# A change to a kernel

A Trainium2 kernel in Tile. Each change is traced through the code before it is run; then its result is given, and at the end why.

## The inputs

From the reference program:

~~~python
kernel_name = 'mk_conv_seq_d2_conv_nhwc96_6575f0'
~~~

The reference program's inputs, by name, type and shape:

~~~text
x: float32 [4, 128, 96, 96]
L0_conv_g_w: float32 [64, 128]
L0_conv_g_b: float32 [64]
L0_conv_theta_w: float32 [64, 128]
L0_conv_theta_b: float32 [64]
L0_conv_phi_w: float32 [64, 128]
L0_conv_phi_b: float32 [64]
L0_conv_W_w: float32 [128, 64]
L0_conv_W_b: float32 [128]
L0_conv_bn_gamma: float32 [128]
L0_conv_bn_beta: float32 [128]
L0_conv_bn_mean: float32 [128]
L0_conv_bn_var: float32 [128]
L1_conv_g_w: float32 [64, 128]
L1_conv_g_b: float32 [64]
L1_conv_theta_w: float32 [64, 128]
L1_conv_theta_b: float32 [64]
L1_conv_phi_w: float32 [64, 128]
L1_conv_phi_b: float32 [64]
L1_conv_W_w: float32 [128, 64]
L1_conv_W_b: float32 [128]
L1_conv_bn_gamma: float32 [128]
L1_conv_bn_beta: float32 [128]
L1_conv_bn_mean: float32 [128]
L1_conv_bn_var: float32 [128]
~~~

## The kernel

This version passes the check below.

~~~python
from contextlib import ExitStack
import concourse.bass as bass
import concourse.tile as tile
from concourse import mybir
from concourse.bass import ts
from concourse.masks import make_identity
from concourse._compat import with_exitstack
F32 = mybir.dt.float32
I32 = mybir.dt.int32
AF = mybir.ActivationFunctionType
ALU = mybir.AluOpType
AX = mybir.AxisListType
PSUM = bass.MemoryType.PSUM
P = 128
B, C, CI, H, W = 4, 128, 64, 96, 96
HW = H * W
NK = (H // 2) * (W // 2)
QT = 512
NQ = HW // QT
KT = 128
NKT = NK // KT
GT = 6
CC = 4 * W
MC = 384
NMC = NK // MC
BN_EPS = 1e-5
PARAMS = ["g_w", "g_b", "theta_w", "theta_b", "phi_w", "phi_b", "W_w", "W_b",
          "bn_gamma", "bn_beta", "bn_mean", "bn_var"]
PT = 2 * QT
NP = HW // PT
KB = 2
NB = NKT // KB
J_VISIT, J_NORMALISE, J_PROJECT = 0, (3, 5), (5, 7)
CHUNKS = 6
EXPS = 7
FIRST_GT = 3
WARM = (5, 3)
ORDER = ((0, 0), (1, 0), (0, 1), (2, 0), (1, 1), (3, 0), (2, 1), (3, 1))
SHIFT = 35.0
SUM_MIN, SUM_MAX = 1e-20, 1e30
@with_exitstack
def shifted_blocks(ctx: ExitStack, tc: tile.TileContext, x: bass.AP, layers, out: bass.AP, flag):
    nc = tc.nc
    const = ctx.enter_context(tc.tile_pool(name="const", bufs=1))
    prep = ctx.enter_context(tc.tile_pool(name="prep", bufs=1))
    xp = ctx.enter_context(tc.tile_pool(name="xp", bufs=3))
    kvp = ctx.enter_context(tc.tile_pool(name="kvp", bufs=2))
    work = ctx.enter_context(tc.tile_pool(name="work", bufs=2))
    ps_sc = ctx.enter_context(tc.tile_pool(name="ps_sc", bufs=2, space=PSUM))
    ps_av = ctx.enter_context(tc.tile_pool(name="ps_av", bufs=1, space=PSUM))
    ps_misc = ctx.enter_context(tc.tile_pool(name="ps_misc", bufs=2, space=PSUM))
    engines = {mybir.EngineType.PE, mybir.EngineType.DVE, mybir.EngineType.Activation,
               mybir.EngineType.SP}
    ctx.enter_context(tc.manual_schedule(engines=engines))
    ident = const.tile([P, P], F32, name="ident")
    make_identity(nc, ident)
    eps = const.tile([P, 1], F32, name="eps")
    nc.vector.memset(eps, BN_EPS)
    nshift = const.tile([P, 1], F32, name="nshift")
    nc.vector.memset(nshift, -SHIFT)
    ones = const.tile([P, CI], F32, name="ones")
    nc.vector.memset(ones, 1.0)
    dens = const.tile([P, len(ORDER) * NP], F32, name="dens")
    recs = const.tile([P, len(ORDER) * NP], F32, name="recs")
    for t in (dens, recs):
        nc.vector.memset(t, 0.0)
    def load_x(b, n=6):
        xt = xp.tile([C, HW], F32, tag="x", name=f"x_{b}")
        src = x[b].rearrange("c h w -> c (h w)")
        for i in range(n):
            nc.sync.dma_start(out=xt[:, ts(i, HW // n)], in_=src[:, ts(i, HW // n)])
        return xt
    def as_row(src):
        return src.rearrange("(o c) -> o c", o=1)
    def transposed(src, rows, cols, name, twice=False):
        ps = ps_misc.tile([P, QT], F32, tag="misc", name=f"{name}_ps")
        nc.tensor.transpose(ps[:cols, :rows], src, ident[:rows, :rows])
        t = const.tile([2 * cols if twice else cols, rows], F32, name=name)
        nc.vector.tensor_copy(t[:cols, :], ps[:cols, :rows])
        if twice:
            nc.vector.tensor_copy(t[cols:, :], ps[:cols, :rows])
        return t
    class Layer:
        def __init__(self, l, p):
            self.l, self.p, self.col = l, p, {}
        def load_gphi(self, engines):
            self.gphi_nat = prep.tile([2 * CI, C], F32, name=f"gphi_nat_{self.l}")
            for i, key in enumerate(("g", "phi")):
                engines[i].dma_start(out=self.gphi_nat[ts(i, CI), :], in_=self.p[f"{key}_w"])
        def load_theta(self, engine):
            self.theta_nat = prep.tile([CI, C], F32, name=f"theta_nat_{self.l}")
            engine.dma_start(out=self.theta_nat, in_=self.p["theta_w"])
        def load_W(self, engine):
            self.W_nat = prep.tile([C, CI], F32, name=f"W_nat_{self.l}")
            engine.dma_start(out=self.W_nat, in_=self.p["W_w"])
        def make_std(self):
            self.std = prep.tile([C, 1], F32, name=f"std_{self.l}")
            nc.scalar.activation(self.std, self.col["bn_var"], AF.Sqrt, bias=eps)
        def make_gphi(self):
            self.gphi = transposed(self.gphi_nat, 2 * CI, C, f"gphiT_{self.l}")
        def make_theta(self):
            self.theta = transposed(self.theta_nat, CI, C, f"thetaT_{self.l}")
        def make_scale(self):
            self.inv = prep.tile([C, 1], F32, name=f"inv_{self.l}")
            nc.vector.reciprocal(self.inv, self.std)
            nc.vector.tensor_mul(self.inv, self.inv, self.col["bn_gamma"])
            self.W_bn = prep.tile([C, CI], F32, name=f"W_bn_{self.l}")
            nc.vector.tensor_scalar(self.W_bn, self.W_nat, self.inv, None, ALU.mult)
        def make_W(self):
            self.W = transposed(self.W_bn, C, CI, f"WT_{self.l}", twice=True)
        def make_shift(self):
            ps = ps_misc.tile([P, QT], F32, tag="misc", name=f"shift_ps_{self.l}")
            nc.tensor.matmul(
                ps[:, :1], lhsT=self.W[:CI, :], rhs=self.col["g_b"][:CI, :],
                start=True, stop=True,
            )
            shift = const.tile([C, 1], F32, name=f"shift_{self.l}")
            nc.vector.tensor_sub(shift, self.col["W_b"], self.col["bn_mean"])
            nc.vector.scalar_tensor_tensor(
                shift, shift, self.inv, self.col["bn_beta"], op0=ALU.mult, op1=ALU.add
            )
            nc.vector.tensor_add(shift, shift, ps[:, :1])
            self.shift = shift
    def columns(wanted, name, engine):
        rows = prep.tile([len(wanted), C], F32, name=f"rows_{name}")
        for i, (w, key) in enumerate(wanted):
            n = w.p[key].shape[0]
            for h in range(C // n):
                engine.dma_start(out=rows[i : i + 1, ts(h, n)], in_=as_row(w.p[key]))
        def make():
            cols = transposed(rows, len(wanted), C, f"cols_{name}")
            for i, (w, key) in enumerate(wanted):
                w.col[key] = cols[:, i : i + 1]
        return make
    class Block:
        def __init__(self, xt, w, store, name):
            self.xt, self.w, self.store, self.name = xt, w, store, name
        def begin_keys(self, gt):
            name, self.gt = self.name, gt
            self.gphi = kvp.tile([P, NK], F32, tag="gphi", name=f"gphi_{name}", bufs=1)
            self.phi = kvp.tile([P, NK], F32, tag="phi", name=f"phi_{name}")
            self.gT = kvp.tile([P, NKT, CI], F32, tag="gT", name=f"gT_{name}")
            self.centre = kvp.tile([P, 1], F32, tag="centre", name=f"centre_{name}")
        def products(self, r, ps):
            for h in range(2):
                nc.tensor.matmul(
                    ps[ts(h, CI), :CC], lhsT=self.w.gphi[:, ts(h, CI)],
                    rhs=self.xt[:, ts(r, CC)], start=True, stop=True,
                )
        def pool(self, r, ps):
            nc.vector.tensor_reduce(
                self.gphi[:, ts(r, CC // 4)].rearrange("p (h w) -> p h w", w=W // 2),
                ps[:, :CC].rearrange("p (h a w b) -> p h w a b", a=2, b=2, w=W // 2),
                AX.XY,
                ALU.max,
            )
        def pooled(self, r):
            ps = ps_misc.tile([P, QT], F32, tag="misc", name=f"gphi_ps_{self.name}_{r}")
            self.products(r, ps)
            self.pool(r, ps)
        def pooled_2(self, r):
            ps = ps_sc.tile([P, PT], F32, tag="sc", name=f"gphi_ps_{self.name}_{r}")
            for step in (self.products, self.pool):
                for c in range(2):
                    step(r + c, ps[:, ts(c, QT)])
        def spread_phi(self, i):
            gphi, phi, centre, n = self.gphi, self.phi, self.centre, self.gt * KT
            keys = ts(i, n)
            if i == 0:
                nc.vector.tensor_reduce(centre[CI:, :], gphi[CI:, keys], AX.X, ALU.add)
                nc.vector.tensor_scalar(centre[CI:, :], centre[CI:, :], -1.0 / n, None, ALU.mult)
            nc.scalar.activation(
                phi[CI:, keys], gphi[CI:, keys], AF.Identity, bias=centre[CI:, :]
            )
            nc.scalar.copy(phi[:CI, keys], phi[CI:, keys])
        def spread_g(self, i):
            gt = self.gt
            ps = ps_misc.tile([P, QT], F32, tag="misc", name=f"gT_ps_{self.name}_{i}")
            for j in range(gt):
                nc.tensor.transpose(
                    ps[:, ts(j, CI)], self.gphi[:CI, ts(i * gt + j, KT)], ident[:CI, :CI]
                )
            nc.vector.tensor_copy(
                self.gT[:, ts(i, gt), :],
                ps[:, : gt * CI].rearrange("p (t c) -> p t c", c=CI),
            )
        def spread(self, i):
            self.spread_phi(i)
            self.spread_g(i)
        def chunk_steps(self, i):
            return [lambda r=r: self.pooled(r) for r in range(i * CHUNKS, (i + 1) * CHUNKS)]
    class Pair:
        def __init__(self, blk, p, number):
            self.blk, self.p, self.number = blk, p, number
            self.name = f"{blk.name}_{p}"
            self.es = {}
            self.last = number == len(ORDER) * NP - 1
        def theta(self, ps):
            for h in range(2):
                nc.tensor.matmul(
                    ps[ts(h, CI), :], lhsT=self.blk.w.theta,
                    rhs=self.blk.xt[:, ts(2 * self.p + h, QT)], start=True, stop=True,
                )
        def take_theta(self, ps):
            self.th = work.tile([P, QT], F32, tag="theta", name=f"theta_{self.name}", bufs=3)
            nc.scalar.activation(self.th, ps, AF.Identity, bias=self.blk.w.col["theta_b"])
        def scores(self, k):
            ps = ps_sc.tile([P, PT], F32, tag="sc", name=f"sc_{self.name}_{k}")
            for c in range(2):
                for h in range(2):
                    nc.tensor.matmul(
                        ps[ts(c, CI), ts(h, QT)],
                        lhsT=self.blk.phi[ts(h, CI), ts(2 * k + c, CI)],
                        rhs=self.th[ts(h, CI), :], start=True, stop=True,
                    )
            e = work.tile([P, PT], F32, tag="exp", name=f"exp_{self.name}_{k}", bufs=EXPS)
            nc.scalar.activation(e, ps, AF.Exp, bias=nshift)
            self.es[k] = e
            if k == 1:
                self.sum = work.tile([P, PT], F32, tag="sum", name=f"sum_{self.name}", bufs=3)
                nc.vector.tensor_add(self.sum, self.es[0], e)
            elif k > 1 and not (self.last and k == NKT - 1):
                nc.vector.tensor_add(self.sum, self.sum, e)
        def values(self, k):
            if k == 0:
                self.av = ps_av.tile([P, PT], F32, tag="av", name=f"av_{self.name}")
            e = self.es[k]
            for h in range(2):
                for r in range(2):
                    nc.tensor.matmul(
                        self.av[ts(h, CI), ts(r, QT)], lhsT=self.blk.gT[ts(r, CI), k, :],
                        rhs=e[ts(r, CI), ts(h, QT)],
                        start=(k == 0), stop=(k == NKT - 1),
                    )
            if k == NKT - 1 and not self.last:
                self.halves = work.tile([P, PT], F32, tag="halves", name=f"halves_{self.name}")
                nc.scalar.copy(self.halves, self.av)
        def denominators(self, ps):
            parts = [self.sum, self.es[NKT - 1]] if self.last else [self.sum]
            for i, part in enumerate(parts):
                for h in range(2):
                    nc.tensor.matmul(
                        ps[ts(h, CI), :], lhsT=ones, rhs=part[:, ts(h, QT)],
                        start=(i == 0), stop=(i == len(parts) - 1),
                    )
        def inverses(self, src):
            for i in range(QT // P):
                nc.vector.reciprocal(self.rc[:, ts(i, P)], src[:, ts(i, P)])
        def take_denominators(self, ps):
            n = self.number
            self.rc = self.sum[:, :QT]
            nc.scalar.activation(self.rc, ps, AF.Identity, accum_out=dens[:, n : n + 1])
        def note(self, to):
            n = self.number
            nc.scalar.activation(to, self.rc, AF.Identity, accum_out=recs[:, n : n + 1])
        def add_halves(self):
            self.y = self.halves[:, :QT]
            nc.vector.tensor_add(self.y, self.y, self.halves[:, QT:])
        def normalise(self):
            nc.vector.tensor_mul(self.y, self.y, self.rc)
        def project(self):
            pss = []
            for h in range(2):
                pss.append(ps_misc.tile([P, QT], F32, tag="misc", name=f"W_ps_{self.name}_{h}"))
            for c in range(2):
                for h in range(2):
                    nc.tensor.matmul(
                        pss[h][ts(c, CI), :], lhsT=self.blk.w.W[ts(h, CI), ts(c, CI)],
                        rhs=self.y[ts(h, CI), :], start=True, stop=True,
                    )
            for h in range(2):
                dst = self.blk.xt[:, ts(2 * self.p + h, QT)]
                nc.vector.scalar_tensor_tensor(
                    dst, pss[h], self.blk.w.shift, dst, op0=ALU.add, op1=ALU.add
                )
            if self.blk.store is not None:
                cols = ts(self.p, PT)
                nc.sync.dma_start(out=self.blk.store[:, cols], in_=self.blk.xt[:, cols])
        def finish(self, den, check, result):
            n = QT // 2
            halves = work.tile([P, PT], F32, tag="halves", name=f"halves_{self.name}")
            y, half = halves[:, :QT], halves[:, QT:]
            nc.scalar.copy(half, self.av[:, QT:])
            nc.vector.tensor_add(y, self.av[:, :QT], half)
            for i in range(2):
                nc.vector.tensor_mul(y[:, ts(i, n)], y[:, ts(i, n)], self.rc[:, ts(i, n)])
            nc.scalar.activation(
                self.th, den, AF.Identity, accum_out=dens[:, self.number : self.number + 1]
            )
            self.note(self.th)
            pss = [
                ps_sc.tile([P, PT], F32, tag="sc", name=f"W_ps_{self.name}_{i}") for i in range(2)
            ]
            for i in range(2):
                for c in range(2):
                    for h in range(2):
                        nc.tensor.matmul(
                            pss[i][ts(c, CI), h * QT : h * QT + n],
                            lhsT=self.blk.w.W[ts(h, CI), ts(c, CI)],
                            rhs=y[ts(h, CI), ts(i, n)], start=True, stop=True,
                        )
            check()
            for i in range(2):
                for h in range(2):
                    first = (2 * self.p + h) * QT + i * n
                    dst = self.blk.xt[:, first : first + n]
                    nc.vector.scalar_tensor_tensor(
                        dst, pss[i][:, h * QT : h * QT + n], self.blk.w.shift, dst,
                        op0=ALU.add, op1=ALU.add,
                    )
                    nc.sync.dma_start(out=self.blk.store[:, first : first + n], in_=dst)
                if i == 0:
                    result()
    class Two:
        def __init__(self, one, two):
            self.both = (one, two)
        def denominators(self, ps):
            for i, pair in enumerate(self.both):
                for h in range(2):
                    nc.tensor.matmul(
                        ps[ts(2 * i + h, 32), :], lhsT=ones[:, :32],
                        rhs=pair.sum[:, ts(h, QT)], start=True, stop=True,
                    )
        def take_denominators(self, ps):
            self.both[0].take_denominators(ps)
            self.rc = self.both[0].rc
        def invert(self):
            self.both[0].inverses(self.rc)
            for i, pair in enumerate(self.both):
                pair.add_halves()
                pair.rc = pair.halves[:, QT:]
                for h in range(2):
                    for n in range(2):
                        nc.sync.dma_start(
                            out=pair.rc[ts(2 * h + n, 32), :], in_=self.rc[ts(2 * i + h, 32), :]
                        )
        def note(self):
            n = self.both[0].number
            nc.scalar.activation(self.rc, self.rc, AF.Identity, accum_out=recs[:, n : n + 1])
    ws = [Layer(l, p) for l, p in enumerate(layers)]
    ws[0].load_gphi((nc.scalar, nc.sync))
    xs = {0: load_x(0, 12)}
    ws[0].load_theta(nc.scalar)
    first_cols = columns(
        [(ws[0], "theta_b"), (ws[0], "bn_var"), (ws[1], "bn_var")], "first", nc.scalar
    )
    nc.scalar.preload_act_table(AF.Sqrt)
    rest = ("bn_gamma", "bn_beta", "bn_mean", "W_b", "g_b")
    other_cols = columns(
        [(w, key) for w in ws for key in rest] + [(ws[1], "theta_b")], "other", nc.sync
    )
    ws[0].load_W(nc.sync)
    ws[1].load_gphi((nc.sync, nc.sync))
    ws[1].load_theta(nc.sync)
    ws[1].load_W(nc.sync)
    blocks = []
    for b, l in ORDER:
        store = out[b].rearrange("c h w -> c (h w)") if l else None
        blocks.append(Block(None, ws[l], store, f"{b}_{l}"))
    def begin(n, gt=GT):
        blocks[n].xt = xs[ORDER[n][0]]
        blocks[n].begin_keys(gt)
    pairs = [Pair(blk, p, n * NP + p) for n, blk in enumerate(blocks) for p in range(NP)]
    total = len(pairs) * NB
    def visit(q, steps):
        two = Two(pairs[q - 2], pairs[q - 1]) if q > 1 else None
        later = pairs[q + 1 : q + 3]
        steps = list(steps)
        chunks = len(steps) > 1
        if chunks:
            for step in steps[:2]:
                step()
            ps = ps_sc.tile([P, PT], F32, tag="sc", name=f"den_theta_ps_{q}")
            den, room = ps[:, :QT], ps[:, QT:]
        else:
            den = ps_misc.tile([P, QT], F32, tag="misc", name=f"den_ps_{q}")
            room = ps_sc.tile([P, PT], F32, tag="sc", name=f"theta_ps_{q}_0")[:, :QT]
        if two:
            two.denominators(den)
        later[0].theta(room)
        if two:
            two.take_denominators(den)
        later[0].take_theta(room)
        if chunks:
            steps[2]()
        if len(later) > 1:
            room = ps_sc.tile([P, PT], F32, tag="sc", name=f"theta_ps_{q}_1")[:, :QT]
            later[1].theta(room)
            later[1].take_theta(room)
        for step in steps[3 if chunks else 0 :]:
            step()
        if two:
            two.invert()
        return two
    warm = ps_av.tile([P, PT], F32, tag="av", name="warm_ps")
    def busy(n):
        for i in range(n):
            nc.tensor.matmul(warm[:, :P], lhsT=ident, rhs=ident, start=True, stop=True)
    begin(0, FIRST_GT)
    b0 = blocks[0]
    busy(WARM[0])
    ws[0].make_gphi()
    busy(WARM[1])
    ws[0].make_theta()
    b0.pooled(0)
    b0.pooled(1)
    first_cols()
    for w in ws:
        w.make_std()
    nc.scalar.preload_act_table(AF.Exp)
    b0.pooled_2(2)
    th = ps_sc.tile([P, PT], F32, tag="sc", name="theta_ps_0")[:, :QT]
    pairs[0].theta(th)
    pairs[0].take_theta(th)
    b0.spread_phi(0)
    b0.pooled(4)
    b0.pooled(5)
    b0.pooled_2(6)
    b0.spread_phi(1)
    b0.spread_g(0)
    xs[1] = load_x(1)
    between = {0: 8, 1: 12, 3: 16, 4: 20}
    after = {
        0: [lambda: b0.spread_g(1)],
        1: [lambda: b0.spread_phi(2), lambda: b0.spread_g(2)],
        2: [lambda: b0.spread_phi(3), lambda: b0.spread_g(3)],
        4: [lambda: b0.spread_phi(4), lambda: b0.spread_g(4)],
        5: [lambda: b0.spread_phi(5), lambda: b0.spread_g(5)],
        6: [other_cols, ws[0].make_scale, ws[1].make_scale],
        7: [ws[0].make_W, ws[0].make_shift],
        NB: [ws[1].make_gphi, ws[1].make_theta],
        2 * NB: [ws[1].make_W, ws[1].make_shift],
    }
    keys, begins = {}, {}
    for n in range(1, len(blocks)):
        first = (n - 1) * NP
        first += first % 2 if n > 1 else 2
        for i in range(HW // CC // CHUNKS):
            keys.setdefault(first + 2 * i, [])[:0] = blocks[n].chunk_steps(i)
        begins[first] = n
        for i in range(NKT // GT):
            q = first + 2 * (((i + 1) * GT * KT * 4 // CC - 1) // CHUNKS + 1)
            step = lambda n=n, i=i: blocks[n].spread(i)
            if q < n * NP:
                keys.setdefault(q, []).append(step)
            else:
                after[(n * NP - 1) * NB + J_PROJECT[0]] = [step]
    loads = {4: 2, 31: 3}
    two = None
    for t in range(total + 1):
        if t < total:
            q, j = divmod(t, NB)
            if j == 0 and q in loads:
                xs[loads[q]] = load_x(loads[q])
            for k in range(j * KB, (j + 1) * KB):
                pairs[q].scores(k)
        if t in between:
            b0.pooled(between[t])
            b0.pooled(between[t] + 1)
            b0.pooled_2(between[t] + 2)
        if t:
            q, j = divmod(t - 1, NB)
            if two and q % 2 == 0 and j in J_PROJECT:
                two.both[J_PROJECT.index(j)].project()
            if q == len(pairs) - 1 and j == J_PROJECT[1]:
                pairs[-2].project()
            if t <= total:
                for k in range(j * KB, (j + 1) * KB):
                    pairs[q].values(k)
            if q == len(pairs) - 1 and j == J_VISIT:
                den = ps_misc.tile([P, QT], F32, tag="misc", name="den_ps")
                pairs[-2].denominators(den)
                pairs[-2].take_denominators(den)
                pairs[-2].inverses(pairs[-2].rc)
                pairs[-2].add_halves()
            if two and q % 2 == 0 and j in J_NORMALISE:
                if j == J_NORMALISE[0]:
                    two.note()
                two.both[J_NORMALISE.index(j)].normalise()
            if q == len(pairs) - 1 and j == J_NORMALISE[0]:
                pairs[-2].note(pairs[-2].rc)
                pairs[-2].normalise()
            if t == total - 1:
                den = ps_misc.tile([P, QT], F32, tag="misc", name="den_last_ps")
                pairs[-1].denominators(den)
                pairs[-1].rc = pairs[-1].sum[:, :QT]
                pairs[-1].inverses(den)
            if q % 2 == 0 and j == J_VISIT:
                if q in begins:
                    begin(begins[q])
                two = visit(q, keys.pop(q, []))
        for step in after.pop(t, []):
            step()
    assert not keys and not after
    good = const.tile([P, 2], F32, name="good")
    count = const.tile([1, 2], F32, name="count")
    good_ps = ps_misc.tile([P, QT], F32, tag="misc", name="good_ps")
    def check():
        for i, (sums, limit) in enumerate(((dens, SUM_MAX), (recs, 1.0 / SUM_MIN))):
            nc.vector.tensor_reduce(good[:, i : i + 1], sums, AX.X, ALU.add)
            nc.vector.tensor_scalar(good[:, i : i + 1], good[:, i : i + 1], limit, None, ALU.is_le)
        nc.tensor.matmul(good_ps[:1, :2], lhsT=ones[:, :1], rhs=good, start=True, stop=True)
    def result():
        nc.vector.tensor_reduce(count[:, 0:1], good_ps[:1, :2], AX.X, ALU.add)
        nc.vector.tensor_scalar(count[:, 1:2], count[:, 0:1], 2.0 * P, None, ALU.is_lt)
        nc.vector.tensor_copy(flag, count[:, 1:2])
    pairs[-1].finish(den, check, result)
@with_exitstack
def general_blocks(ctx: ExitStack, tc: tile.TileContext, x: bass.AP, layers, out: bass.AP):
    nc = tc.nc
    const = ctx.enter_context(tc.tile_pool(name="const", bufs=1))
    prep = ctx.enter_context(tc.tile_pool(name="prep", bufs=2))
    xp = ctx.enter_context(tc.tile_pool(name="xp", bufs=2))
    yp = ctx.enter_context(tc.tile_pool(name="yp", bufs=1))
    kvp = ctx.enter_context(tc.tile_pool(name="kvp", bufs=2))
    work = ctx.enter_context(tc.tile_pool(name="work", bufs=3))
    ps_max = ctx.enter_context(tc.tile_pool(name="ps_max", bufs=3, space=PSUM))
    ps_sc = ctx.enter_context(tc.tile_pool(name="ps_sc", bufs=2, space=PSUM))
    ps_av = ctx.enter_context(tc.tile_pool(name="ps_av", bufs=2, space=PSUM))
    ps_misc = ctx.enter_context(tc.tile_pool(name="ps_misc", bufs=1, space=PSUM))
    ident = const.tile([P, P], F32, name="ident")
    make_identity(nc, ident)
    eps = const.tile([P, 1], F32, name="eps")
    nc.vector.memset(eps, BN_EPS)
    def load_x(b):
        xt = xp.tile([C, HW], F32, tag="x", name=f"x_{b}")
        src = x[b].rearrange("c h w -> c (h w)")
        n = 6
        for i in range(n):
            nc.sync.dma_start(out=xt[:, ts(i, HW // n)], in_=src[:, ts(i, HW // n)])
        return xt
    def as_column(src):
        return src.rearrange("(c o) -> c o", o=1)
    def column(src, name):
        t = const.tile([src.shape[0], 1], F32, name=name)
        nc.scalar.dma_start(out=t, in_=as_column(src))
        return t
    def transposed(src, rows, cols, name):
        ps = ps_misc.tile([P, QT], F32, tag="misc", name=f"{name}_ps")
        nc.tensor.transpose(ps[:cols, :rows], src, ident[:rows, :rows])
        t = const.tile([cols, rows], F32, name=name)
        nc.vector.tensor_copy(t, ps[:cols, :rows])
        return t
    def load_layer(l, p):
        w = {}
        for name, pair in (("theta", ("theta", "theta")), ("gphi", ("g", "phi"))):
            nat = prep.tile([2 * CI, C], F32, tag="wnat", name=f"{name}_nat_{l}")
            bias = const.tile([2 * CI, 1], F32, name=f"{name}_b_{l}")
            for i, key in enumerate(pair):
                nc.scalar.dma_start(out=nat[ts(i, CI), :], in_=p[f"{key}_w"])
                nc.scalar.dma_start(out=bias[ts(i, CI), :], in_=as_column(p[f"{key}_b"]))
            w[name] = transposed(nat, 2 * CI, C, f"{name}T_{l}")
            w[f"{name}_b"] = bias
        W_b = column(p["W_b"], f"W_b_{l}")
        gamma = column(p["bn_gamma"], f"gamma_{l}")
        beta = column(p["bn_beta"], f"beta_{l}")
        mean = column(p["bn_mean"], f"mean_{l}")
        var = column(p["bn_var"], f"var_{l}")
        std = const.tile([C, 1], F32, name=f"std_{l}")
        nc.scalar.activation(std, var, AF.Sqrt, bias=eps)
        inv = const.tile([C, 1], F32, name=f"inv_{l}")
        nc.vector.reciprocal(inv, std)
        nc.vector.tensor_mul(inv, inv, gamma)
        shift = const.tile([C, 1], F32, name=f"shift_{l}")
        nc.vector.tensor_sub(shift, W_b, mean)
        nc.vector.scalar_tensor_tensor(shift, shift, inv, beta, op0=ALU.mult, op1=ALU.add)
        w["shift"] = shift
        W_nat = prep.tile([C, CI], F32, tag="Wnat", name=f"W_nat_{l}")
        nc.scalar.dma_start(out=W_nat, in_=p["W_w"])
        W_bn = prep.tile([C, CI], F32, tag="Wbn", name=f"W_bn_{l}")
        nc.vector.tensor_scalar(W_bn, W_nat, inv, None, ALU.mult)
        w["W"] = transposed(W_bn, C, CI, f"WT_{l}")
        return w
    def keys_and_values(xt, w, name):
        gphi = kvp.tile([P, NK], F32, tag="gphi", name=f"gphi_{name}")
        phi1 = kvp.tile([CI + 1, NK], F32, tag="phi1", name=f"phi1_{name}")
        gT = kvp.tile([P, NKT, 2 * CI], F32, tag="gT", name=f"gT_{name}")
        nc.gpsimd.memset(phi1[CI:, :], 1.0)
        nc.gpsimd.memset(gT[:, :, CI:], 1.0)
        def pooled(r):
            ps = ps_sc.tile([P, QT], F32, tag="sc", name=f"gphi_ps_{name}_{r}")
            nc.tensor.matmul(
                ps[:, :CC], lhsT=w["gphi"], rhs=xt[:, ts(r, CC)], start=True, stop=True
            )
            full = work.tile([P, CC], F32, tag="full", name=f"full_{name}_{r}")
            nc.scalar.activation(full, ps[:, :CC], AF.Identity, bias=w["gphi_b"])
            half = work.tile([P, CC // 2], F32, tag="half", name=f"half_{name}_{r}")
            fv = full.rearrange("p (n d) -> p n d", d=2)
            nc.vector.tensor_max(half, fv[:, :, 0], fv[:, :, 1])
            hv = half.rearrange("p (h d w) -> p h d w", d=2, w=W // 2)
            nc.vector.tensor_max(
                gphi[:, ts(r, CC // 4)].rearrange("p (h w) -> p h w", w=W // 2),
                hv[:, :, 0],
                hv[:, :, 1],
            )
        def spread(i):
            keys = ts(i, GT * KT)
            nc.scalar.copy(phi1[:CI, keys], gphi[CI:, keys])
            ps = ps_max.tile([P, QT], F32, tag="mx", name=f"gT_ps_{name}_{i}")
            for j in range(GT):
                nc.tensor.transpose(
                    ps[:, ts(j, CI)], gphi[:CI, ts(i * GT + j, KT)], ident[:CI, :CI]
                )
            nc.vector.tensor_copy(
                gT[:, ts(i, GT), :CI],
                ps[:, : GT * CI].rearrange("p (t c) -> p t c", c=CI),
            )
        per = GT * KT * 4 // CC
        for r in range(HW // CC):
            pooled(r)
            if r % per == 0 and r:
                spread(r // per - 1)
        spread(NKT // GT - 1)
        return gphi, phi1, gT
    def stage1(xt, w, phis, name):
        th = work.tile([P, QT], F32, tag="theta", name=f"theta_{name}")
        mx = work.tile([P, QT // P, NMC], F32, tag="mxs", name=f"mx_{name}")
        nm = work.tile([P, QT // P], F32, tag="nm", name=f"nm_{name}")
        def theta():
            ps = ps_misc.tile([P, QT], F32, tag="misc", name=f"theta_ps_{name}")
            nc.tensor.matmul(ps, lhsT=w["theta"], rhs=xt, start=True, stop=True)
            nc.scalar.activation(th, ps, AF.Identity, bias=w["theta_b"])
        def pair(a, c):
            pss = []
            for h in range(2):
                ps = ps_max.tile([P, QT], F32, tag="mx", name=f"max_ps_{name}_{a}_{c + h}")
                nc.tensor.matmul(
                    ps[:, :MC],
                    lhsT=th[ts(h, CI), ts(a, P)],
                    rhs=phis[h][ts(h, CI), ts(c + h, MC)],
                    start=True,
                    stop=True,
                )
                pss.append(ps)
            for h in range(2):
                nc.vector.tensor_reduce(
                    mx[:, a, c + h : c + h + 1], pss[h][:, :MC], AX.X, ALU.max
                )
        def negmax():
            nc.vector.tensor_reduce(nm, mx, AX.X, ALU.max, negate=True)
        def row():
            ps = ps_misc.tile([P, QT], F32, tag="misc", name=f"m_ps_{name}")
            for a in range(QT // P):
                nc.tensor.transpose(ps[:1, ts(a, P)], nm[:, a : a + 1], ident)
            nc.scalar.copy(th[CI : CI + 1, :], ps[:1, :])
        steps = {0: theta}
        n = 2
        for a in range(QT // P):
            for c in range(0, NMC, 2):
                steps[n] = lambda a=a, c=c: pair(a, c)
                n += 1
        steps[n] = negmax
        steps[n + 2] = row
        return th, steps
    def finish(av, xt, w, dst, store, name):
        rc = work.tile([CI, QT], F32, tag="rc", name=f"rc_{name}")
        y = work.tile([CI, QT], F32, tag="y", name=f"y_{name}")
        def recip(i):
            nc.vector.reciprocal(rc[:, ts(i, P)], av[CI:, ts(i, P)])
        def norm():
            nc.vector.tensor_mul(y, av[:CI, :], rc)
        def project():
            ps = ps_misc.tile([P, QT], F32, tag="misc", name=f"W_ps_{name}")
            nc.tensor.matmul(ps, lhsT=w["W"], rhs=y, start=True, stop=True)
            nc.vector.scalar_tensor_tensor(
                dst, ps, w["shift"], xt, op0=ALU.add, op1=ALU.add
            )
            if store is not None:
                nc.sync.dma_start(out=store, in_=dst)
        steps = {i: (lambda i=i: recip(i)) for i in range(QT // P)}
        steps[QT // P] = norm
        steps[QT // P + 2] = project
        return steps
    def run(steps):
        for s in sorted(steps):
            steps[s]()
    def stage2(th, phi1, gT, hooks, name):
        av = ps_av.tile([P, QT], F32, tag="av", name=f"av_{name}")
        es = {}
        def scores(k):
            ps = ps_sc.tile([P, QT], F32, tag="sc", name=f"sc_{name}_{k}")
            nc.tensor.matmul(
                ps, lhsT=phi1[:, ts(k, KT)], rhs=th[: CI + 1, :], start=True, stop=True
            )
            e = work.tile([P, QT], F32, tag="exp", name=f"exp_{name}_{k}", bufs=4)
            nc.scalar.activation(e, ps, AF.Exp)
            es[k] = e
        scores(0)
        for k in range(NKT):
            if k + 1 < NKT:
                scores(k + 1)
            for steps in hooks:
                if k in steps:
                    steps[k]()
            nc.tensor.matmul(
                av, lhsT=gT[:, k, :], rhs=es.pop(k), start=(k == 0), stop=(k == NKT - 1)
            )
        return av
    def block(xt, w, yt, store, name):
        gphi, phi1, gT = keys_and_values(xt, w, name)
        phis = (phi1, gphi)
        th, first = stage1(xt[:, ts(0, QT)], w, phis, f"{name}_0")
        run(first)
        ending = {}
        for i in range(NQ):
            tag = f"{name}_{i}"
            hooks = [ending]
            nxt = None
            if i + 1 < NQ:
                nxt, steps = stage1(xt[:, ts(i + 1, QT)], w, phis, f"{name}_{i + 1}")
                hooks.append(steps)
            av = stage2(th, phi1, gT, hooks, tag)
            if yt is not None:
                dst, to = yt[:, ts(i, QT)], None
            else:
                dst = work.tile([C, QT], F32, tag="out", name=f"out_{tag}")
                to = store[:, ts(i, QT)]
            ending = finish(av, xt[:, ts(i, QT)], w, dst, to, tag)
            th = nxt
        run(ending)
    xt = load_x(0)
    ws = [load_layer(l, p) for l, p in enumerate(layers)]
    for b in range(B):
        nxt = load_x(b + 1) if b + 1 < B else None
        yt = yp.tile([C, HW], F32, tag="y1", name=f"y1_{b}")
        block(xt, ws[0], yt, None, f"{b}_0")
        block(yt, ws[1], None, out[b].rearrange("c h w -> c (h w)"), f"{b}_1")
        xt = nxt
def nonlocal_blocks(tc: tile.TileContext, x: bass.AP, layers, out: bass.AP):
    with tc.tile_pool(name="flag", bufs=1) as pool:
        flag = pool.tile([1, 1], I32, name="flag")
        shifted_blocks(tc, x, layers, out, flag)
        bad = tc.nc.values_load(flag[0:1, 0:1])
        with tc.If(bad > 0):
            general_blocks(tc, x, layers, out)
_INS = ["x"] + [f"L{l}_conv_{p}" for l in range(2) for p in PARAMS]
_OUTS = [((B, C, H, W), "float32")]
def kernel(**inputs):
    import numpy as _np
    import concourse.bacc as _bacc
    import concourse.tile as _tile
    from concourse import mybir as _mybir
    from concourse.bass_utils import run_bass_kernel_spmd as _run
    nc = _bacc.Bacc("TRN2", target_bir_lowering=False, num_devices=1)
    arrays, args = {}, {}
    for name in _INS:
        a = _np.ascontiguousarray(inputs[name])
        arrays[f"in_{name}_dram"] = a
        args[name] = nc.dram_tensor(f"in_{name}_dram", a.shape, _mybir.dt.from_np(a.dtype), kind="ExternalInput").ap()
    outs = []
    for i, (shape, dtype) in enumerate(_OUTS):
        dt = _mybir.dt.from_np(_np.dtype(dtype))
        outs.append(nc.dram_tensor(f"out_{i}_dram", shape, dt, kind="ExternalOutput").ap())
    layers = [{p: args[f"L{l}_conv_{p}"] for p in PARAMS} for l in range(2)]
    with _tile.TileContext(nc) as tc:
        nonlocal_blocks(tc, args["x"], layers, outs[0])
    r = _run(nc, [arrays], core_ids=[0])
    got = tuple(r.results[0][f"out_{i}_dram"] for i in range(len(_OUTS)))
    return got[0]
~~~

## The check

Each version is built for the chip and then run in the instruction-level simulator with its race detector on. The run must end, and the outputs must be finite and agree with the reference within bounds. A version can fail by a data race, a semaphore race, a deadlock, NaN or inf, wrong values, a read of memory that it has not written, or a refusal by the build. The simulator fills memory that was never written with NaN and refuses most reads of bytes that still belong to an earlier tile. Tile gives a tile its slot at its first write; tiles of one tag take their slots in the order in which the code first writes them, while other ready work may be reordered; a deadlock over slots is found when the kernel is built. The race detector takes semaphore waits and drains, with what follows from them, as order. Queue order serves between TensorE's matmuls and transposes, except in the row-tile case below; on another engine it does not order a compute instruction's write after an earlier compute instruction's read, whatever the distance. It also counts as data races, when nothing orders them, two engines on one PSUM bank and 32-partition quadrant, reads included; two matmuls from different row tiles of one tiling mode into one bank and quadrant; and two Pool instructions in which different Q7 cores both read or both write the same 16 partitions, the cores being counted from each operand's start partition. A wait on an engine's compute instruction covers its earlier compute instructions. Most reads of SBUF or PSUM bytes last written under another tensor's name are refused, padding included.

## Change 1, to the kernel above

~~~diff
--- before.py
+++ after.py
@@ -30,11 +30,11 @@
 NP = HW // PT
 KB = 2
 NB = NKT // KB
-J_VISIT, J_NORMALISE, J_PROJECT = 0, (3, 5), (5, 7)
-CHUNKS = 6
 EXPS = 7
 FIRST_GT = 3
 WARM = (5, 3)
+CYCLE = 2 * NB
+CHUNK_SLOTS = (1, 13, 15, 17)
 ORDER = ((0, 0), (1, 0), (0, 1), (2, 0), (1, 1), (3, 0), (2, 1), (3, 1))
 SHIFT = 35.0
 SUM_MIN, SUM_MAX = 1e-20, 1e30
@@ -132,6 +132,15 @@
             for i, (w, key) in enumerate(wanted):
                 w.col[key] = cols[:, i : i + 1]
         return make
+    def two_banks(name):
+        return [ps_misc.tile([P, QT], F32, tag="misc", name=f"{name}_{i}") for i in range(2)]
+    def crosswise(part, take):
+        def half(step):
+            for c in range(2):
+                for i in range(2):
+                    out, lhsT, rhs = part(i, ts(i ^ step, CI), c)
+                    nc.tensor.matmul(out, lhsT=lhsT, rhs=rhs, start=step == 0, stop=step == 1)
+        return (lambda: half(0)), (lambda: half(1)), take
     class Block:
         def __init__(self, xt, w, store, name):
             self.xt, self.w, self.store, self.name = xt, w, store, name
@@ -174,21 +183,27 @@
             )
             nc.scalar.copy(phi[:CI, keys], phi[CI:, keys])
         def spread_g(self, i):
-            gt = self.gt
-            ps = ps_misc.tile([P, QT], F32, tag="misc", name=f"gT_ps_{self.name}_{i}")
-            for j in range(gt):
-                nc.tensor.transpose(
-                    ps[:, ts(j, CI)], self.gphi[:CI, ts(i * gt + j, KT)], ident[:CI, :CI]
-                )
-            nc.vector.tensor_copy(
-                self.gT[:, ts(i, gt), :],
-                ps[:, : gt * CI].rearrange("p (t c) -> p t c", c=CI),
-            )
+            tiles = ts(i, self.gt)
+            g = self.gphi[:CI, :].rearrange("p (t k) -> p t k", k=KT)
+            for k in range(KT // 32):
+                for c in range(CI // 32):
+                    nc.vector.transpose(
+                        self.gT[ts(k, 32), tiles, ts(c, 32)], g[ts(c, 32), tiles, ts(k, 32)]
+                    )
         def spread(self, i):
             self.spread_phi(i)
             self.spread_g(i)
-        def chunk_steps(self, i):
-            return [lambda r=r: self.pooled(r) for r in range(i * CHUNKS, (i + 1) * CHUNKS)]
+        def chunks(self, r):
+            pss = two_banks(f"gphi_ps_{self.name}_{r}")
+            def part(i, rows, c):
+                return (
+                    pss[i][ts(c, CI), :CC], self.w.gphi[rows, ts(c, CI)],
+                    self.xt[rows, ts(r + i, CC)],
+                )
+            def take():
+                for i in range(2):
+                    self.pool(r + i, pss[i])
+            return crosswise(part, take)
     class Pair:
         def __init__(self, blk, p, number):
             self.blk, self.p, self.number = blk, p, number
@@ -216,8 +231,10 @@
             e = work.tile([P, PT], F32, tag="exp", name=f"exp_{self.name}_{k}", bufs=EXPS)
             nc.scalar.activation(e, ps, AF.Exp, bias=nshift)
             self.es[k] = e
+        def add_up(self, k):
+            e = self.es[k]
             if k == 1:
-                self.sum = work.tile([P, PT], F32, tag="sum", name=f"sum_{self.name}", bufs=3)
+                self.sum = work.tile([P, PT], F32, tag="sum", name=f"sum_{self.name}")
                 nc.vector.tensor_add(self.sum, self.es[0], e)
             elif k > 1 and not (self.last and k == NKT - 1):
                 nc.vector.tensor_add(self.sum, self.sum, e)
@@ -243,13 +260,18 @@
                         ps[ts(h, CI), :], lhsT=ones, rhs=part[:, ts(h, QT)],
                         start=(i == 0), stop=(i == len(parts) - 1),
                     )
-        def inverses(self, src):
-            for i in range(QT // P):
+        def inverses(self, src, pieces=range(QT // P)):
+            for i in pieces:
                 nc.vector.reciprocal(self.rc[:, ts(i, P)], src[:, ts(i, P)])
-        def take_denominators(self, ps):
-            n = self.number
-            self.rc = self.sum[:, :QT]
-            nc.scalar.activation(self.rc, ps, AF.Identity, accum_out=dens[:, n : n + 1])
+        def take_denominators(self, ps, to):
+            n, self.rc = self.number, to
+            nc.scalar.activation(to, ps, AF.Identity, accum_out=dens[:, n : n + 1])
+        def move(self, folded):
+            i = self.number % 2
+            nc.sync.dma_start(out=folded[ts(i, CI), :], in_=self.sum[ts(1 - i, CI), :])
+        def fold(self, folded):
+            here = ts(self.number % 2, CI)
+            nc.vector.tensor_add(folded[here, :], folded[here, :], self.sum[here, :])
         def note(self, to):
             n = self.number
             nc.scalar.activation(to, self.rc, AF.Identity, accum_out=recs[:, n : n + 1])
@@ -258,20 +280,19 @@
             nc.vector.tensor_add(self.y, self.y, self.halves[:, QT:])
         def normalise(self):
             nc.vector.tensor_mul(self.y, self.y, self.rc)
-        def project(self):
-            pss = []
-            for h in range(2):
-                pss.append(ps_misc.tile([P, QT], F32, tag="misc", name=f"W_ps_{self.name}_{h}"))
+        def multiply(self):
+            self.pss = two_banks(f"W_ps_{self.name}")
             for c in range(2):
                 for h in range(2):
                     nc.tensor.matmul(
-                        pss[h][ts(c, CI), :], lhsT=self.blk.w.W[ts(h, CI), ts(c, CI)],
+                        self.pss[h][ts(c, CI), :], lhsT=self.blk.w.W[ts(h, CI), ts(c, CI)],
                         rhs=self.y[ts(h, CI), :], start=True, stop=True,
                     )
+        def add(self):
             for h in range(2):
                 dst = self.blk.xt[:, ts(2 * self.p + h, QT)]
                 nc.vector.scalar_tensor_tensor(
-                    dst, pss[h], self.blk.w.shift, dst, op0=ALU.add, op1=ALU.add
+                    dst, self.pss[h], self.blk.w.shift, dst, op0=ALU.add, op1=ALU.add
                 )
             if self.blk.store is not None:
                 cols = ts(self.p, PT)
@@ -311,32 +332,31 @@
                     nc.sync.dma_start(out=self.blk.store[:, first : first + n], in_=dst)
                 if i == 0:
                     result()
-    class Two:
-        def __init__(self, one, two):
-            self.both = (one, two)
-        def denominators(self, ps):
-            for i, pair in enumerate(self.both):
-                for h in range(2):
+    def denominators(both, folded):
+        pss = two_banks(f"den_ps_{both[0].name}")
+        def make():
+            for h in range(2):
+                for i in range(2):
                     nc.tensor.matmul(
-                        ps[ts(2 * i + h, 32), :], lhsT=ones[:, :32],
-                        rhs=pair.sum[:, ts(h, QT)], start=True, stop=True,
+                        pss[i][ts(h, CI), :], lhsT=ones[ts(i, CI), :],
+                        rhs=folded[ts(i, CI), ts(h, QT)], start=True, stop=True,
                     )
-        def take_denominators(self, ps):
-            self.both[0].take_denominators(ps)
-            self.rc = self.both[0].rc
-        def invert(self):
-            self.both[0].inverses(self.rc)
-            for i, pair in enumerate(self.both):
-                pair.add_halves()
-                pair.rc = pair.halves[:, QT:]
-                for h in range(2):
-                    for n in range(2):
-                        nc.sync.dma_start(
-                            out=pair.rc[ts(2 * h + n, 32), :], in_=self.rc[ts(2 * i + h, 32), :]
-                        )
-        def note(self):
-            n = self.both[0].number
-            nc.scalar.activation(self.rc, self.rc, AF.Identity, accum_out=recs[:, n : n + 1])
+        def take():
+            for i in range(2):
+                both[i].take_denominators(pss[i], both[i].halves[:, QT:])
+        return make, take
+    def thetas(both):
+        pss = two_banks(f"theta_ps_{both[0].name}")
+        def part(i, rows, c):
+            pair = both[i]
+            return (
+                pss[i][ts(c, CI), :], pair.blk.w.theta[rows, :],
+                pair.blk.xt[rows, ts(2 * pair.p + c, QT)],
+            )
+        def take():
+            for i in range(2):
+                both[i].take_theta(pss[i])
+        return crosswise(part, take)
     ws = [Layer(l, p) for l, p in enumerate(layers)]
     ws[0].load_gphi((nc.scalar, nc.sync))
     xs = {0: load_x(0, 12)}
@@ -362,36 +382,6 @@
         blocks[n].begin_keys(gt)
     pairs = [Pair(blk, p, n * NP + p) for n, blk in enumerate(blocks) for p in range(NP)]
     total = len(pairs) * NB
-    def visit(q, steps):
-        two = Two(pairs[q - 2], pairs[q - 1]) if q > 1 else None
-        later = pairs[q + 1 : q + 3]
-        steps = list(steps)
-        chunks = len(steps) > 1
-        if chunks:
-            for step in steps[:2]:
-                step()
-            ps = ps_sc.tile([P, PT], F32, tag="sc", name=f"den_theta_ps_{q}")
-            den, room = ps[:, :QT], ps[:, QT:]
-        else:
-            den = ps_misc.tile([P, QT], F32, tag="misc", name=f"den_ps_{q}")
-            room = ps_sc.tile([P, PT], F32, tag="sc", name=f"theta_ps_{q}_0")[:, :QT]
-        if two:
-            two.denominators(den)
-        later[0].theta(room)
-        if two:
-            two.take_denominators(den)
-        later[0].take_theta(room)
-        if chunks:
-            steps[2]()
-        if len(later) > 1:
-            room = ps_sc.tile([P, PT], F32, tag="sc", name=f"theta_ps_{q}_1")[:, :QT]
-            later[1].theta(room)
-            later[1].take_theta(room)
-        for step in steps[3 if chunks else 0 :]:
-            step()
-        if two:
-            two.invert()
-        return two
     warm = ps_av.tile([P, PT], F32, tag="av", name="warm_ps")
     def busy(n):
         for i in range(n):
@@ -431,67 +421,110 @@
         NB: [ws[1].make_gphi, ws[1].make_theta],
         2 * NB: [ws[1].make_W, ws[1].make_shift],
     }
-    keys, begins = {}, {}
+    keys, spreads = {}, {}
     for n in range(1, len(blocks)):
-        first = (n - 1) * NP
-        first += first % 2 if n > 1 else 2
-        for i in range(HW // CC // CHUNKS):
-            keys.setdefault(first + 2 * i, [])[:0] = blocks[n].chunk_steps(i)
-        begins[first] = n
-        for i in range(NKT // GT):
-            q = first + 2 * (((i + 1) * GT * KT * 4 // CC - 1) // CHUNKS + 1)
-            step = lambda n=n, i=i: blocks[n].spread(i)
-            if q < n * NP:
-                keys.setdefault(q, []).append(step)
+        lo = (n - 1) * NP * NB if n > 1 else CYCLE
+        slots = [t for t in range(lo, n * NP * NB - 4) if t % CYCLE in CHUNK_SLOTS]
+        items = HW // CC // 2
+        for i in range(items):
+            keys[slots[i * (len(slots) - 1) // (items - 1)]] = (n, i)
+    loads = {4 * NB + 4: 2, 31 * NB + 4: 3}
+    late = len(pairs) - 2
+    folded, gone, pending = None, [], (None, None)
+    for t in range(total + 1):
+        q, s = 2 * (t // CYCLE), t % CYCLE
+        even, odd = pairs[q : q + 2] if t < total else (None, None)
+        first, second, take = None, *pending
+        pending = (None, None)
+        if t in keys:
+            n, i = keys[t]
+            if i == 0:
+                begin(n)
+            first, *pending = blocks[n].chunks(2 * i)
+            if i % 4 == 3:
+                spreads[t + 2] = lambda n=n, i=i: blocks[n].spread(i // 4)
+        elif t < total and s == 5:
+            if q < late:
+                first, *pending = thetas(pairs[q + 1 : q + 3])
             else:
-                after[(n * NP - 1) * NB + J_PROJECT[0]] = [step]
-    loads = {4: 2, 31: 3}
-    two = None
-    for t in range(total + 1):
+                ps = ps_misc.tile([P, QT], F32, tag="misc", name="theta_ps_last")
+                first, take = (lambda: odd.theta(ps)), (lambda: odd.take_theta(ps))
+        elif gone and s == 3:
+            second, take = denominators(gone, folded)
+        elif gone and s in (8, 11):
+            second, take = gone[s // 11].multiply, gone[s // 11].add
         if t < total:
-            q, j = divmod(t, NB)
-            if j == 0 and q in loads:
-                xs[loads[q]] = load_x(loads[q])
-            for k in range(j * KB, (j + 1) * KB):
-                pairs[q].scores(k)
+            now, j = divmod(t, NB)
+            if s == 0 and q:
+                pairs[q - 1].move(folded)
+                gone = pairs[q - 2 : q]
+            if s == NB and q < late:
+                folded = work.tile([P, PT], F32, tag="folded", name=f"folded_{q}", bufs=1)
+                even.move(folded)
+            if t in loads:
+                xs[loads[t]] = load_x(loads[t])
+        for i in range(KB):
+            if t < total:
+                pairs[now].scores(j * KB + i)
+            if i == 0 and first:
+                first()
+        if second:
+            second()
+        for i in range(KB):
+            if t < total:
+                pairs[now].add_up(j * KB + i)
+            if i == 0 and take:
+                take()
         if t in between:
             b0.pooled(between[t])
             b0.pooled(between[t] + 1)
             b0.pooled_2(between[t] + 2)
+        if gone and s in (9, 12):
+            gone[s // 12].note(gone[s // 12].rc)
         if t:
-            q, j = divmod(t - 1, NB)
-            if two and q % 2 == 0 and j in J_PROJECT:
-                two.both[J_PROJECT.index(j)].project()
-            if q == len(pairs) - 1 and j == J_PROJECT[1]:
-                pairs[-2].project()
-            if t <= total:
-                for k in range(j * KB, (j + 1) * KB):
-                    pairs[q].values(k)
-            if q == len(pairs) - 1 and j == J_VISIT:
-                den = ps_misc.tile([P, QT], F32, tag="misc", name="den_ps")
-                pairs[-2].denominators(den)
-                pairs[-2].take_denominators(den)
-                pairs[-2].inverses(pairs[-2].rc)
-                pairs[-2].add_halves()
-            if two and q % 2 == 0 and j in J_NORMALISE:
-                if j == J_NORMALISE[0]:
-                    two.note()
-                two.both[J_NORMALISE.index(j)].normalise()
-            if q == len(pairs) - 1 and j == J_NORMALISE[0]:
-                pairs[-2].note(pairs[-2].rc)
-                pairs[-2].normalise()
-            if t == total - 1:
-                den = ps_misc.tile([P, QT], F32, tag="misc", name="den_last_ps")
-                pairs[-1].denominators(den)
-                pairs[-1].rc = pairs[-1].sum[:, :QT]
-                pairs[-1].inverses(den)
-            if q % 2 == 0 and j == J_VISIT:
-                if q in begins:
-                    begin(begins[q])
-                two = visit(q, keys.pop(q, []))
+            before, j = divmod(t - 1, NB)
+            for k in range(j * KB, (j + 1) * KB):
+                pairs[before].values(k)
+        if t < total:
+            if gone:
+                one, two = gone
+                if s == 1:
+                    two.fold(folded)
+                    two.add_halves()
+                if s in (4, 5):
+                    one.inverses(one.rc, ((0, 1), (2, 3))[s - 4])
+                if s == 6:
+                    one.normalise()
+                if s in (6, 7, 8):
+                    two.inverses(two.rc, ((0,), (1, 2), (3,))[s - 6])
+                if s == 9:
+                    two.normalise()
+            if s == 10:
+                even.add_halves()
+            if s == 12 and q < late:
+                even.fold(folded)
+            if q == late:
+                if s == 10:
+                    den = ps_misc.tile([P, QT], F32, tag="misc", name="den_ps")
+                    even.denominators(den)
+                    even.take_denominators(den, even.sum[:, :QT])
+                    even.inverses(even.rc)
+                if s == 13:
+                    even.note(even.rc)
+                    even.normalise()
+                if s == 15:
+                    even.multiply()
+                    even.add()
+        if t == total - 1:
+            den = ps_misc.tile([P, QT], F32, tag="misc", name="den_last_ps")
+            pairs[-1].denominators(den)
+            pairs[-1].rc = pairs[-1].sum[:, :QT]
+            pairs[-1].inverses(den)
+        if t in spreads:
+            spreads.pop(t)()
         for step in after.pop(t, []):
             step()
-    assert not keys and not after
+    assert not spreads and not after
     good = const.tile([P, 2], F32, name="good")
     count = const.tile([1, 2], F32, name="count")
     good_ps = ps_misc.tile([P, QT], F32, tag="misc", name="good_ps")
~~~

### Trace

1. Hunks. Here t is the loop step, s = t % 18 and q is the even pair of the cycle.
- Constants: `CYCLE` = 18, `CHUNK_SLOTS` = (1, 13, 15, 17).
- `two_banks` takes both `misc` PSUM slots; `crosswise` splits K=128 into two 64-row tiles accumulated over two steps.
- `spread_g` becomes eight VectorE transposes from `gphi` into `gT`; `chunks` uses `crosswise`.
- `add_up` is split off; `sum` goes from 3 to 2 bufs.
- `inverses` works in pieces; new `move` (DMA) and `fold` write `folded`.
- `project` splits into `multiply` and `add`.
- `Two` is replaced by `denominators` and `thetas`; `rc` is `halves[:, QT:]`.
- `visit` goes, with its `sc` tiles for theta and denominators.
- New main loop: `keys`, `spreads`, `loads`, `folded` (1 buf).

2. Do two row tiles meet in one bank? Step 0 writes bank i from rows `ts(i, CI)`, step 1 from `ts(i ^ 1, CI)`, same quadrants. The Trainium skill, "PSUM — Partial Sum Buffer", says software must synchronise different row tiles on one bank. TensorE order at t=19: scores(k0), `first()`, scores(k1); at t=20: scores(k2), scores(k3), `second()`. With 2 `sc` slots, scores(k3) needs a slot released by the Exp of k1 or of k2. That Exp waited on matmuls issued after `first()`, and a wait covers the engine's earlier instructions. So `second()` follows a semaphore chain from `first()`. The other `sc` users, `pooled_2`, end at t=4, before the first `thetas` at t=5, and would only add waits. `denominators` and `multiply` send row tile i to bank i only.

3. Accumulation bits. Step 0 has `start=True` for c=0 (partitions 0-63) and c=1 (64-127). The same page gives the zero region as bank × quadrants written, so c=1 leaves the bits of c=0 set. Each bank gets rows 0-63 plus rows 64-127, the full contraction. `lhsT` and `rhs` take the same `rows`, so start partitions match; theta's `lhsT` is 64×64.

4. Can `misc` deadlock? Both slots are held from `first` to `take`: s=1-2, 5-6, 13-14, 15-16, 17-0, and within s=3, 8, 11. No override of `pending` lands on s=2, 6, 14, 16 or 0. Other users: `pooled` at t≤4; `after[6]`, `[7]`, `[9]`, `[18]` run at the end of their step, after `take`, and `keys` begins at t=19. `after[5]` falls inside a hold but `spread_g` no longer touches PSUM. At q=70 the last chunk (t=559) is long past; `den_ps` at s=10 is released before s=11. `den_last_ps` and `good_ps` make two at the end.

5. Key schedule. n=1: slots 19, 31, 33, 35, 37, 49, 51, 53, 55, 67, 69, 71, 73 are 13; `i*12//11` gives 0..10 and 12, all distinct; last spread at t=75, block 1 scores from 81. n=2: 17 slots 85..157, indices 0, 1, 2, 4, 5, 7, 8, 10, 11, 13, 14, 16; last spread at 159, scores from 162. n=7: slots 487..559. Four items are 8 chunks × 96 = 768 keys = `GT*KT`, and `spreads[t + 2]` follows the `take` at t+1. The closing assert holds.

6. Do layer-1 blocks read finished `xt`? Block 2 chunks at t=85, 87, 89 read columns below 2304, pairs 0-2, added by t=44. Pair 8 is added at t=98; the next chunk is at 103. Block 7: t=487 reads columns 0-767; pairs 52 and 53 are added at 494 and 497, before 499. `load_x(3)` at t=283 needs the slot of `x_0`, whose last user, pair 26, is added at t=260. Theta for pair 9 (t=77) comes after `begin(1)` at t=19, so `xt` is set.

7. `sum` with 2 bufs. `sum(q)` is first written at s=0 and takes the slot of q-2, last read by `even.fold` at the previous s=12. `sum(q+1)` at s=9 takes that of q-1, last read by `two.fold` at s=1. `even.move` at s=9 follows `add_up(17)` at s=8; the odd `move` at s=0 follows s=17. At q=70 `even.sum` serves as `rc` until s=13, while pair 71 uses the slot of 69: no third tile is wanted.

8. `folded`. Even pair: DMA `folded[0:64] <- sum[64:128]`, then `fold` adds `sum[0:64]` at s=12. Odd pair: `folded[64:128] <- sum[0:64]` at s=0, plus `sum[64:128]` at s=1. All 128 partitions are written before the matmuls at s=3, and the next tile's first write is at s=9. Both `fold` inputs start at one partition. `pss[i][ts(h, CI)]` holds the 128-key total for query half h, the layout of `y`.

9. `halves`, 2 bufs. `halves(q)` is copied at s=9 and needs the slot of q-2, whose last access is `note` at s=9. The line `if gone and s in (9, 12)` stands before `values`, so ScalarE does not wait on its own later work. `halves(q+1)` at s=0 replaces q-1, finished at s=12. `add_halves` (s=10, s=1) reads `[:, QT:]` before `take` overwrites it at s=3; both are accesses of one tile, which Tile orders. Pieces 0-3 are inverted by s=5 and s=8, `normalise` runs at s=6 and 9, `multiply` at 8 and 11.

10. `theta`, 3 bufs: at s=6 the live tiles are q, q+1, q+2; q-1 ended at the previous s=17. `exp`: two made per step and freed one step later, well inside 7. SBUF loses one 4 KiB `sum` buffer and gains one 4 KiB `folded`, so the total is unchanged.

11. VectorE transposes. Both operands are SBUF, shape [32, gt, 32]. The Trainium skill, "VectorE: DVE Perf Modes", gives this path as independent 32×32 blocks, SBUF destination. Block (k, c) of tile t moves `g[32c+p, t, 32k+f]` to `gT[32k+f, t, 32c+p]`; k=0..3 and c=0..1 cover all of `gT[:, tiles, :]`. Starts are 0, 32, 64, 96, and with one input the instruction is not of the two-input hang form. Whether the builder takes a 3-D pattern with different start quadrants the Trainium skill does not say. `gphi[:CI]` is written by `pool` before each spread.

12. End. At t=648 only `values` runs; `finish` finds `den`, `rc`, `av` and a `halves` slot freed at s=12. Every pair writes its own column of `dens` and `recs`, and sums within `SUM_MAX` and `1.0 / SUM_MIN` leave `flag` at 0.

13. Weighing. No fault follows from the printed lines. The riskiest new access is the step-1 matmul from the other row tile into the same bank; it is closed by `if second: second()` standing after both `scores` calls of the next step, whose `sc` slot wait reaches back past `first()`. The remaining exposure is a refusal of the 3-D VectorE transpose, then a detector that does not see the chain of step 2. The version should pass.

Verdict before the run: it passes the check (chance of passing: 66 in 100).

### Result

The version passed the check. It also gave the right result on a Trainium2 chip.

## Why change 1 passed

A near version failed with a data race:

~~~text
PsumBankConflict: PSUM bank conflict (core 0): PE WRITE(theta_ps_0_0_1_0_445) and the earlier PE WRITE(theta_ps_0_0_1_0_445) both use PSUM bank 7, partitions 0-31, and nothing orders them: the earlier instruction is PE instruction #142 and engine PE is only synchronized with PE instructions through #125. PSUM collision: two Tensor Engine matmuls from different row tiles (stationary operands at SBUF partitions 0 and 64, tiling mode 64x64) write the same PSUM bank quadrant (partitions 0-63 and 0-63) without ordering. The PE array runs different row tiles of one tiling mode concurrently; on trn2 this is NRT error 1004 (PSUM_COLLISION) at 4 or more fp32 columns per matmul and silently wrong sums [cut]
~~~

From that version to this one (the hunks that bear on the fault; 2 others are left out):

~~~diff
--- before.py
+++ after.py
@@ -429,27 +431,27 @@
     loads = {4 * NB + 4: 2, 31 * NB + 4: 3}
     late = len(pairs) - 2
-    folded, gone = None, []
+    folded, gone, pending = None, [], (None, None)
     for t in range(total + 1):
         q, s = 2 * (t // CYCLE), t % CYCLE
         even, odd = pairs[q : q + 2] if t < total else (None, None)
-        item, steps = (None, None, None), []
+        first, second, take = None, *pending
+        pending = (None, None)
         if t in keys:
             n, i = keys[t]
             if i == 0:
                 begin(n)
-            item = blocks[n].chunks(2 * i)
+            first, *pending = blocks[n].chunks(2 * i)
             if i % 4 == 3:
                 spreads[t + 2] = lambda n=n, i=i: blocks[n].spread(i // 4)
         elif t < total and s == 5:
             if q < late:
-                item = thetas(pairs[q + 1 : q + 3])
+                first, *pending = thetas(pairs[q + 1 : q + 3])
             else:
                 ps = ps_misc.tile([P, QT], F32, tag="misc", name="theta_ps_last")
-                item = (lambda: odd.theta(ps)), None, (lambda: odd.take_theta(ps))
+                first, take = (lambda: odd.theta(ps)), (lambda: odd.take_theta(ps))
         elif gone and s == 3:
-            item = denominators(gone, folded)
+            second, take = denominators(gone, folded)
         elif gone and s in (8, 11):
-            pair = gone[s // 11]
-            item = pair.multiply, None, pair.add
+            second, take = gone[s // 11].multiply, gone[s // 11].add
         if t < total:
             now, j = divmod(t, NB)
@@ -462,12 +464,20 @@
             if t in loads:
                 xs[loads[t]] = load_x(loads[t])
-            for k in range(j * KB, (j + 1) * KB):
-                pairs[now].scores(k)
+        for i in range(KB):
+            if t < total:
+                pairs[now].scores(j * KB + i)
+            if i == 0 and first:
+                first()
+        if second:
+            second()
+        for i in range(KB):
+            if t < total:
+                pairs[now].add_up(j * KB + i)
+            if i == 0 and take:
+                take()
         if t in between:
             b0.pooled(between[t])
             b0.pooled(between[t] + 1)
             b0.pooled_2(between[t] + 2)
-        if item[0]:
-            item[0]()
         if gone and s in (9, 12):
             gone[s // 12].note(gone[s // 12].rc)
@@ -476,8 +486,4 @@
             for k in range(j * KB, (j + 1) * KB):
                 pairs[before].values(k)
-        if item[1]:
-            item[1]()
-        if item[2]:
-            item[2]()
         if t < total:
             if gone:
~~~

The weak place is `crosswise`: step 0 and step 1 write the same bank and quadrants from rows `ts(i, CI)` and `ts(i ^ 1, CI)`, two row tiles. The deciding rule stands in the message and in the Trainium skill, "PSUM — Partial Sum Buffer": different row tiles may not use one bank at once, and software must synchronise them. Queue order does not serve.

The near version ran `item[0]()`, then `values`, then `item[1]()` in one step. Its message names tile `theta_ps_0_0_1_0`, bank 7, stationary operands at partitions 0 and 64: the two halves of `thetas` for pairs 1 and 2, called at t=5. At that step `values` reads Exps of the previous step's scores, so no wait reached past `item[0]()`; PE was synchronised only through #125, and the earlier write was #142.

The passing version carries the second half in `pending` to the next step, where `if second: second()` follows both `scores` calls. TensorE order, `values` aside, is scores(k0), `first()`, scores(k1), scores(k2), scores(k3), `second()`. With `ps_sc` at `bufs=2`, scores(k3) needs a slot freed by the Exp of k1 or k2, that Exp waited on matmuls issued after `first()`, and a wait covers the engine's earlier instructions. scores(k2) alone would not do: its slot comes from the Exp of k0, whose matmuls precede `first()`.

The trace in hindsight. Step 2 decided it: the chain through the `sc` slot is the ordering that the near version lacked. Step 6 says "the next chunk is at 103"; by the indices of step 5, chunks of block 2 also run at t=105, 109 and later, and 103 is indeed the first after t=98, so it stands. The slot lists, spread times (75, 159) and add times (44, 98, 260, 494, 497) recount correctly. Step 2 names only `pooled_2` as another user of `sc`, which is incomplete: `theta_ps_0` before the loop and the two `W_ps` tiles of `finish` use that tag too, but none of them falls between a `first()` and its `second()`, so the conclusion stands. Step 8's "128-key total" is the total over all 2304 keys, because each row of `sum` already adds up 18 key tiles. Step 11 left the 3-D VectorE transpose to unknown builder behaviour; the build accepted it and the chip gave the right result. The doubt in step 13 that the detector might miss the chain is settled too.

To carry over. When a contraction is split into row tiles that accumulate into one PSUM bank, list the TensorE instructions after the first half, up to the first matmul of the second, and find an explicit drain or one that waits on a semaphore chain starting from the first half's last matmul or a later one. Matmuls in between that wait only on older work order nothing.
